# A change to a kernel

A Trainium2 kernel in raw Bass. Each change is traced through the code before it is run; then its result is given, and at the end why.

## The inputs

From the reference program:

~~~python
kernel_name = 'mk_adaln_ffn_d1_seqx_r2_eb3615'
_drawn_inputs = setup_inputs
def setup_inputs(seed: int=0):
    np.random.seed(seed)
    _w = jnp.asarray
    def _rec_inputs():
        import jax
        import jax.numpy as jnp
        _rk = jax.random.key(seed)
        x = -0.0003929 + 0.9999 * jax.random.normal(jax.random.fold_in(_rk, 1), (4, 1024, 512), jnp.float32)
        _lenS = 1024 - jax.random.randint(jax.random.fold_in(_rk, 7), (4,), 0, max(1, 1024 // 4) + 1, jnp.int32)
        _lenS2 = 1024 - jax.random.randint(jax.random.fold_in(_rk, 8), (4,), 0, max(1, 1024 // 4) + 1, jnp.int32)
        itok_B_0_63 = jax.random.randint(jax.random.fold_in(_rk, 11), (4,), 0, 64, jnp.int32)
        return (x, itok_B_0_63)
    x, itok_B_0_63 = _rec_inputs()
    def _L0_cond_setup():
        import jax, jax.numpy as jnp
        import numpy as np
        NUM_CATEGORIES = 64
        INPUT_DIM = 512
        HIDDEN_DIM = 512
        B = 128
        S = 64
        key = jax.random.key(seed)
        kx, kc, kw = jax.random.split(key, 3)
        x = jax.random.normal(kx, (B, S, INPUT_DIM), dtype=jnp.float32)
        cat_ids = jax.random.randint(kc, (B,), 0, NUM_CATEGORIES, dtype=jnp.int32)
        W = 0.02 * jax.random.normal(kw, (NUM_CATEGORIES, INPUT_DIM, HIDDEN_DIM), dtype=jnp.float32)
        b = jnp.zeros((NUM_CATEGORIES, HIDDEN_DIM), dtype=jnp.float32)
        return {'x': x, 'cat_ids': cat_ids, 'W': W, 'b': b}
    _L0_cond_all = _L0_cond_setup()
    _L0_cond_in = {k: v for k, v in _L0_cond_all.items() if k in ('W', 'b')}
    del _L0_cond_all
    def _L0_ffn_setup():
        import math
        import jax, jax.numpy as jnp
        import numpy as np
        B, S, D, F, E = (8, 1024, 512, 2048, 8)
        CAPACITY_FACTOR = 1.0
        key = jax.random.key(seed)
        k1, k2, k3, k4 = jax.random.split(key, 4)
        x = jax.random.normal(k1, (B, S, D), dtype=jnp.float32)
        Wr = jax.random.normal(k2, (D, E), dtype=jnp.float32) * (1.0 / math.sqrt(D))
        W1 = jax.random.normal(k3, (E, D, F), dtype=jnp.float32) * (1.0 / math.sqrt(D))
        W2 = jax.random.normal(k4, (E, F, D), dtype=jnp.float32) * (1.0 / math.sqrt(F))
        return {'x': x, 'Wr': Wr, 'W1': W1, 'W2': W2}
    _L0_ffn_all = _L0_ffn_setup()
    _L0_ffn_in = {k: v for k, v in _L0_ffn_all.items() if k in ('Wr', 'W1', 'W2')}
    del _L0_ffn_all
    return {'x': x, 'itok_B_0_63': itok_B_0_63, 'L0_cond_W': _L0_cond_in['W'], 'L0_cond_b': _L0_cond_in['b'], 'L0_ffn_Wr': _L0_ffn_in['Wr'], 'L0_ffn_W1': _L0_ffn_in['W1'], 'L0_ffn_W2': _L0_ffn_in['W2']}
def setup_inputs(seed=0):
    import zlib
    import numpy as np
    out = dict(_drawn_inputs(seed))
    spreads = {'L0_cond_b': (0.0, 0.1)}
    factors = {}
    for name, (base, spread) in spreads.items():
        noise = np.random.default_rng([zlib.crc32(name.encode()), seed]).standard_normal(out[name].shape)
        drawn = base * np.exp(spread * noise) if base else spread * noise
        out[name] = jnp.asarray(drawn.astype(out[name].dtype))
    for name, factor in factors.items():
        out[name] = (out[name] * factor).astype(out[name].dtype)
    return out
~~~

## The kernel

This version passes the check below. Parts that the changes do not touch are left out, as marked.

~~~python
import concourse.bass as bass
from concourse import mybir
from contextlib import ExitStack
def moe_kernel(nc, x, x_t, cat, cond_w, cond_wt, cond_b, cond_br, w_r, w_1, w_2, out, h_rows):
    f32, f32r = mybir.dt.float32, mybir.dt.float32r
    bf16, f16, u32 = mybir.dt.bfloat16, mybir.dt.float16, mybir.dt.uint32
    ALU = mybir.AluOpType
    ACTF = mybir.ActivationFunctionType
    AX = mybir.AxisListType
    P = 128
    TOKENS, D = x.shape
    E = w_r.shape[1]
    F = w_1.shape[2]
    CATS = cond_w.shape[0]
    BATCH = cat.shape[1]
    CAP = TOKENS // E
    DK = D // P
    CH = 512
    TPC = CH // P
    NCH = TOKENS // CH
    NT = TOKENS // P
    CPB = NCH // BATCH
    SB = CAP // P
    FT = F // P
    QF = CH // P
    QN = F // CH
    HB = 2 * QF
    HI, LO = 0, 1
    TPB = TPC * CPB
    G = 32
    M_TURN = [4, 8, 13, 18]
    M_SUM = [5, 10, 15, 20]
    ROUTE = [6, 11, 16, 21]
    CHOOSE = [8, 13, 18, 23]
    PLACE = [10, 15, 20, 25]
    FILL = [13, 18, 23, 27]
    SPLIT_X = [None, None, (3, 4), (6, 7), (12, 14), (16, 17), (21, 22), (22, 24)]
    SPLIT_W = [None, (4, 4, 5, 5), (11, 11, 12, 13), (16, 17, 18, 19)]
    KEEP_FIRST = 12
    LATE = 3
    EARLY = TOKENS - LATE * P
    BY_TILE = NT - 2 * TPC
    SPLIT_W1 = [NT - 8, NT - 5]
    TURN = {2 * QF - 1: (0, 1), 3 * QF - 1: (2, 3)}
    Q = 6
    SKIP = 2 * TOKENS
    G = 32
    NG = CAP // G
    NQ = P // G
    ctx = ExitStack()
    with ctx:
        def sb(name, shape, dt):
            return ctx.enter_context(nc.sbuf_tensor(name, shape, dt))
        def sem(name):
            return ctx.enter_context(nc.semaphore(name))
        stage = sb("stage", [P, 4, DK, CH], f32)
        with nc.sbuf_tensor("x_more", [P, 2, DK, CH], f32) as x_more:
            pass
        w1s = [sb(f"w1_split{n}", [P, 2, DK, CH], f32r) for n in (1, 0)][::-1]
        w2s = sb("w2_split", [P, 2, 2, DK, CH], f32r)
        xts = sb("xt_split", [P, 4, 2, DK, CH], f32r)
        late_rows = xts[:, 1, :, :, :]
        early_rows = x_more[:, 0, :, :]
        x_in = [stage[:, 2, :, :], stage[:, 3, :, :], x_more[:, 0, :, :], x_more[:, 1, :, :]]
        hts = xts[:, 2:4, :, :, :].rearrange("p c a (h r) n -> p (c a h) r n", r=2)
        rows = sb("rows", [P, 2, TPC, D], f32)
        b_rows = sb("b_rows", [P, BATCH, D], f32)
        select = sb("select", [P, TPB, CAP], bf16)
        logits_t = sb("logits_t", [P, CPB, P], f32)
        m_rows = sb("m_rows", [P, P], f32)
        ident = sb("ident", [P, P], f32)
        iota_c = sb("iota_c", [P, CAP], f16)
        before = sb("before", [P, P], bf16)
        ones = sb("ones", [P, P], bf16)
        wr32 = sb("wr32", [P, DK, G], f32)
# ... lines 76 to 92 left out
        payload = sb("payload", [P, NT, Q], bf16)
        packed = sb("packed", [P, TPB, E, Q], bf16)
        ranks = sb("ranks", [P, TPB, E], f32)
        place_all = sb("place_all", [P, NT], f32)
        drop_f = sb("drop_f", [P, NT], f32)
        drop_all = sb("drop_all", [P, NT], u32)
        table = sb("table", [P, SB, E, Q], f32)
        tok_f = sb("tok_f", [P, E, SB], f32)
        hole = sb("hole", [P, E, SB], f32)
        tok_all = sb("tok_all", [P, E, SB], u32)
        late_rel = sb("late_rel", [P, LATE], f32)
        window = sb("window", [P, LATE], f32)
        window_at = sb("window_at", [P, LATE], mybir.dt.int32)
        late_sel = sb("late_sel", [P, LATE, P], f32r)
        put_all = sb("put_all", [P, E, SB], u32)
        p_low = sb("p_low", [P, E, SB], f32)
        part = sb("part", [P, 1], f32)
        spread_w = sb("spread_w", [P, NQ, NQ, G], f32)
        idx_all = sb("idx_all", [P, E, NG], u32)
        p_all = sb("p_all", [P, E, SB], f32)
        p_cur = sb("p_cur", [P, SB], f32)
        y_ps = ctx.enter_context(nc.psum_tensor("y_ps", [P, SB, D], f32))
        acc_ps = ctx.enter_context(nc.psum_tensor("acc_ps", [P, 2, CH], f32))
        tp_ps = ctx.enter_context(nc.psum_tensor("tp_ps", [P, 2, CH], f32))
        cond_ps = [acc_ps[:, 0, :], acc_ps[:, 1, :], tp_ps[:, 1, :]]
        def cond_bank(n):
            return y_ps[:, 3, :] if n == TPC - 1 else cond_ps[n if n < TPC else (n - TPC) % 3]
# ... lines 120 to 152 left out
        s_rank = sem("rank_done")
        s_sel = sem("select_done")
        s_tab = sem("table_step_done")
        s_dve = sem("vector_chain")
        s_acc = sem("acc_full")
        s_accf = sem("acc_free")
        s_hmid = sem("h_tiles_stored")
        s_hlast = sem("late_h_stored")
        s_zero = sem("early_rows_zeroed")
        s_tok = sem("tokens_ready")
        s_win = sem("windows_ready")
        s_late = sem("late_select_done")
        s_latehi = sem("late_hi_done")
        s_latelo = sem("late_lo_done")
        s_hst = [sem(f"h_stored{n}") for n in range(2)]
        s_xrow = sem("x_rows_loaded")
        s_xfree = sem("x_rows_free")
        s_drop = sem("dropped_rows_written")
        s_idx = sem("tables_ready")
        s_spread = sem("slots_spread")
        s_quart = sem("quarter_tables_ready")
        s_hq = sem("h_quarters_gathered")
        s_hhi = sem("hidden_hi_done")
        s_w1hi = sem("w1_hi_done")
        s_w1lo = sem("w1_lo_done")
        s_w2hi = sem("w2_hi_done")
        s_w2lo = sem("w2_lo_done")
        s_tp = sem("xe_transposed")
        s_xehi = sem("xe_hi_done")
        s_xelo = sem("xe_lo_done")
# ... lines 183 to 189 left out
        A_LOADS = [BATCH, BATCH - 1, 1, 2]
# ... lines 191 to 199 left out
        def _(sp):
            def load_w1(e, q, slot):
                sp.dma_start(stage[:, slot, :, :],
                             w1_v[:, bass.ds(e, 1), :, q * CH:(q + 1) * CH].rearrange("p o k f -> p (o k) f")
                             ).then_inc(s_stage[slot], 16)
            def load_w2(n, slot):
                sp.dma_start(stage[:, 2 + slot, :, :],
                             w2_v[:, bass.ds(n, 1), :, :].rearrange("p o k d -> p (o k) d")
                             ).then_inc(s_stage[2 + slot], 16)
            sp.dma_start(cat_sb[0:1, :], cat).then_inc(s_cat, 16)
            sp.wait_ge(s_cat, 16)
            def load_cat(b):
                return sp.value_load(cat_sb[0:1, b:b + 1], min_val=0, max_val=CATS - 1)
            cats = [load_cat(0)]
            def cond_view(b):
                return cond_w[bass.ds(cats[b], 1), :, :].rearrange("o (k p) h -> p (o k) h", p=P)
            for k in range(DK):
                if k >= 1:
                    sp.dma_start(stage[:, 2, k, :], xt_v[:, k, 0:CH]).then_inc(s_x0[k], 16)
                sp.dma_start(stage[:, 1, k, :], cond_view(0)[:, k, :]).then_inc(s_w0[k], 16)
            def load_cond_wt(b):
                sp.dma_start(stage[:, 0, :, :], cond_wt[bass.ds(cats[b], 1), :, :].rearrange(
                    "o (p k) d -> p (o k) d", p=P)).then_inc(s_stage[0], 16)
            def load_xt(c):
                sp.dma_start(x_in[c % 4], xt_v[:, :, c * CH:(c + 1) * CH]).then_inc(s_xin[c % 4], 16)
            def load_bias_rows(b):
                sp.dma_start(b_rows[:, b, :], cond_br[bass.ds(cats[b], 1), :].to_broadcast([P, D])
                             ).then_inc(s_brow[b], 16)
# ... lines 228 to 236 left out
            def load_next_xt(c):
                sp.wait_ge(s_xlo, DK + 2 * (c - 4))
                sp.wait_ge(s_lt, c - 3)
                load_xt(c)
# ... lines 241 to 247 left out
            def load_cond(b):
                sp.wait_ge(s_wlo, DK * b)
                sp.dma_start(stage[:, 1, :, :], cond_view(b)).then_inc(s_stage[1], 16)
                load_bias_rows(b)
# ... lines 252 to 275 left out
            def load_x_rows(e):
                sp.dma_start(b_rows[:, :, :], x_v[:, bass.ds(e, 1), :, :].rearrange("p o t d -> p (o t) d")
                             ).then_inc(s_xrow, 16)
            def load_later(e, q):
                later = q + 2
                sp.wait_ge(s_w1lo, e * (2 * QN) + 2 * (q + 1))
                load_w1(e + later // QN, later % QN, q % 2)
                sp.wait_ge(s_w2lo, e * (2 * QN) + 2 * (q + 1))
                load_w2(e * QN + later, q % 2)
# ... lines 285 to 299 left out
        def _(pool):
# ... lines 301 to 327 left out
            def gather_early():
                for s in range(SB):
                    pool.indirect_dma_start(
                        out=early_rows[:, s, :], out_offset=None, in_=h_rows[0:EARLY, :],
                        in_offset=bass.IndirectOffsetOnAxis(ap=tok_all[:, 0, s:s + 1], axis=0),
                        bounds_check=EARLY - 1, oob_is_err=False).then_inc(s_hg[s], 16)
            def gather_x(e):
                for s in range(SB):
                    pool.indirect_dma_start(
                        out=rows[:, 1, s, :], out_offset=None, in_=x,
                        in_offset=bass.IndirectOffsetOnAxis(ap=tok_all[:, e, s:s + 1], axis=0),
                        bounds_check=TOKENS - 1, oob_is_err=False).then_inc(s_xg, 16)
            def gather_quarters(e):
                for t in range(NG):
                    pool.indirect_dma_start(
                        out=h_quart[:, t * P:(t + 1) * P], out_offset=None, in_=h_parts,
                        in_offset=bass.IndirectOffsetOnAxis(ap=idx_all[:, e, t:t + 1], axis=0),
                        bounds_check=NQ * TOKENS - 1, oob_is_err=False).then_inc(s_hq, 16)
# ... lines 346 to 361 left out
            for e in range(E):
# ... lines 363 to 368 left out
                for t in range(BATCH):
                    pool.indirect_dma_start(
                        out=out, out_offset=bass.IndirectOffsetOnAxis(ap=drop_all[:, BATCH * e + t:BATCH * e + t + 1],
                                                                      axis=0),
                        in_=b_rows[:, t, :], in_offset=None,
                        bounds_check=TOKENS - 1, oob_is_err=False).then_inc(s_drop, 16)
                for s in range(SB):
                    pool.wait_ge(s_y, SB * e + s + 2)
                    pool.indirect_dma_start(
                        out=out, out_offset=bass.IndirectOffsetOnAxis(ap=put_all[:, e, s:s + 1], axis=0),
                        in_=rows[:, 1, s, :], in_offset=None,
                        bounds_check=TOKENS - 1, oob_is_err=False).then_inc(s_put, 16)
                pool.wait_ge(s_put, 16 * SB * (e + 1))
                pool.wait_ge(s_drop, 16 * BATCH * (e + 1))
                pool.sem_inc(s_xfree, 1)
# ... lines 384 to 386 left out
        def _(act):
            def split_xt(c, h):
                act.wait_ge(s_xin[c % 4], 16 * (c // 4 + (c % 4 > 0)))
                if c >= 4:
                    act.wait_ge(s_acc, TPC * (c - 3))
                ks = slice(2 * h, 2 * h + 2)
                nc.scalar.activation(xts[:, c % 4, HI, ks, :], x_in[c % 4][:, ks, :], ACTF.Copy
                                     ).then_inc(s_xhi, 1)
            def split_first(k):
                act.wait_ge(s_x0[k], 16)
                nc.scalar.activation(xts[:, 0, HI, k, :], stage[:, 2, k, :], ACTF.Copy).then_inc(s_xhi, 1)
            def split_cond(b, k):
                if b == 0:
                    act.wait_ge(s_w0[k], 16)
                else:
                    act.wait_ge(s_stage[1], 16 * b)
                if b >= 2:
                    act.wait_ge(s_acc, TPC * CPB * (b - 1))
                nc.scalar.activation(w2s[:, b % 2, HI, k, :], stage[:, 1, k, :], ACTF.Copy
                                     ).then_inc(s_whi, 1)
            def copy_turned(b):
                act.wait_ge(s_turn, b + 1)
                if b >= 1:
                    act.wait_ge(s_m, b)
                nc.scalar.activation(m_rows[:, :], turn_ps, ACTF.Copy).then_inc(s_turnc, 1)
            def copy_logits(b):
                act.wait_ge(s_mcopy, b + 1)
                act.wait_ge(s_lt, CPB * (b + 1))
                nc.scalar.activation(logits_t[:, :, :].rearrange("p c n -> p (c n)"), logits_ps, ACTF.Identity,
                                     bias=bias_g[:, b:b + 1]).then_inc(s_ltc, 1)
            def exps(b):
                act.wait_ge(s_diff, b + 1)
                nc.scalar.activation(expo[:, :, :], diff[:, :, :], ACTF.Exp).then_inc(s_exp, 1)
            def split_w1(half, stage_count, slot):
                act.wait_ge(s_stage[slot], stage_count)
                ks = slice(2 * half, 2 * half + 2)
                nc.scalar.activation(w1s[slot][:, HI, ks, :], stage[:, slot, ks, :], ACTF.Copy
                                     ).then_inc(s_w1hi, 1)
            def split_w2(half, stage_count, slot):
                act.wait_ge(s_stage[2 + slot], stage_count)
                ks = slice(2 * half, 2 * half + 2)
                nc.scalar.activation(w2s[:, slot, HI, ks, :], stage[:, 2 + slot, ks, :], ACTF.Copy
                                     ).then_inc(s_w2hi, 1)
            act.dma_start(stage[:, 2, 0, :], xt_v[:, 0, 0:CH]).then_inc(s_x0[0], 16)
            for k in range(DK):
                split_first(k)
# ... lines 433 to 435 left out
            for n in range(NT):
                if n in M_TURN:
                    copy_turned(M_TURN.index(n))
                if n in ROUTE:
                    copy_logits(ROUTE.index(n))
                if n in CHOOSE:
                    exps(CHOOSE.index(n))
                for c in range(2, NCH):
                    for h in range(2):
                        if SPLIT_X[c][h] == n:
                            split_xt(c, h)
                for b in range(1, BATCH):
                    for k in range(DK):
                        if SPLIT_W[b][k] == n:
                            split_cond(b, k)
                if n in SPLIT_W1:
                    split_w1(SPLIT_W1.index(n), 16 * (A_LOADS[0] + 1), 0)
            for i in range(LATE):
                act.wait_ge(s_accf, NT - LATE + i + 1)
                nc.scalar.activation(late_rows[:, HI, i, :], rows[:, 1, TPC - LATE + i, :], ACTF.Copy
                                     ).then_inc(s_latehi, 1)
            def split_xe(n, par, k, bank):
                act.wait_ge(s_tp, n + 1)
                nc.scalar.activation(xts[:, par, HI, k, :], bank, ACTF.Copy).then_inc(s_xehi, 1)
            for k in range(DK):
                split_xe(k, 0, k, y_ps[:, k, :])
            with act.Fori(0, E // 2) as pair:
                for par in range(2):
                    for j in range(FT):
                        q, m = j // QF, j % QF
                        tile = pair * (2 * FT) + par * FT + j
                        act.wait_ge(s_acc, NT + 1 + tile)
                        nc.scalar.activation(hts[:, j % HB, HI, :], acc_ps[:, j % 2, :], ACTF.Relu
                                             ).then_inc(s_hhi, 1)
# ... lines 470 to 479 left out
        def _(dve):
            chained = [0]
            def then(ins):
                chained[0] += 1
                ins.then_inc(s_dve, 1)
                dve.wait_ge(s_dve, chained[0])
            def split_xt(c, h):
                dve.wait_ge(s_xhi, DK + 2 * (c - 1) + h + 1)
                ks = slice(2 * h, 2 * h + 2)
                nc.vector.tensor_tensor(xts[:, c % 4, LO, ks, :], x_in[c % 4][:, ks, :],
                                        xts[:, c % 4, HI, ks, :].bitcast(f32), ALU.subtract).then_inc(s_xlo, 1)
            def split_first(k):
                dve.wait_ge(s_xhi, k + 1)
                nc.vector.tensor_tensor(xts[:, 0, LO, k, :], stage[:, 2, k, :],
                                        xts[:, 0, HI, k, :].bitcast(f32), ALU.subtract).then_inc(s_xlo, 1)
            def split_cond(b, k):
                dve.wait_ge(s_whi, DK * b + k + 1)
                nc.vector.tensor_tensor(w2s[:, b % 2, LO, k, :], stage[:, 1, k, :],
                                        w2s[:, b % 2, HI, k, :].bitcast(f32), ALU.subtract).then_inc(s_wlo, 1)
            def copy_m(b):
                dve.wait_ge(s_m, b + 1)
                if b >= 2:
                    dve.wait_ge(s_ltc, b - 1)
                if b == 0:
                    nc.vector.tensor_copy(bias_g[:, :], bias_ps)
                nc.vector.tensor_copy(m32[:, b % 2, :, :].rearrange("p k g -> p (k g)"), m_ps).then_inc(s_mcopy, 1)
            def store_h(c, t):
                n = TPC * c + t
                if t == 0 and c >= 2:
                    dve.wait_ge(s_hst[c % 2], 16 * (c // 2))
                dve.wait_ge(s_acc, n + 1)
                if n % (TPC * CPB) == 0:
                    dve.wait_ge(s_brow[c // CPB], 16)
                nc.vector.tensor_tensor(rows[:, c % 2, t, :], cond_bank(n), b_rows[:, c // CPB, :],
                                        ALU.add).then_inc(s_accf, 1)
            def wide(v):
                return v.unsqueeze(2).to_broadcast([P, TPB, E])
# ... lines 517 to 536 left out
            def place(b):
                tiles = slice(TPB * b, TPB * (b + 1))
                dve.wait_ge(s_exp, b + 1)
                then(nc.vector.tensor_reduce(total[:, :], expo[:, :, :], AX.X, ALU.add))
                then(nc.vector.reciprocal(prob[:, :], total[:, :]))
                then(nc.vector.tensor_copy(payload[:, tiles, 3], prob[:, :]))
                then(nc.vector.tensor_tensor(rest[:, :], prob[:, :], payload[:, tiles, 3], ALU.subtract))
                then(nc.vector.tensor_copy(payload[:, tiles, 4], rest[:, :]))
                then(nc.vector.tensor_tensor(payload[:, tiles, 5], rest[:, :], payload[:, tiles, 4], ALU.subtract))
                if b >= 1:
                    dve.wait_ge(s_tab, b)
                nc.vector.tensor_tensor(packed[:, :, :, :],
                                        onehot[:, :, :].unsqueeze(3).to_broadcast([P, TPB, E, Q]),
                                        payload[:, tiles, :].unsqueeze(2).to_broadcast([P, TPB, E, Q]),
                                        ALU.mult)
                dve.wait_ge(s_rank, b + 1)
                then(nc.vector.tensor_tensor(ranks[:, :, :], rank_ps.rearrange("p (t e) -> p t e", t=TPB),
                                             onehot[:, :, :], ALU.mult))
                then(nc.vector.tensor_reduce(place_all[:, tiles], ranks[:, :, :], AX.X, ALU.add))
                for t in range(TPB):
                    last = nc.vector.tensor_scalar(select[:, t, :], iota_c[:, :], place_all[:, TPB * b + t:TPB * b + t + 1], None,
                                                   ALU.is_equal)
                last.then_inc(s_sel, 1)
            def choose_late():
                late = slice(NT - LATE, NT)
                then(nc.vector.tensor_scalar(window[:, :], base_ps, float(CAP - P), None, ALU.min))
                then(nc.vector.tensor_copy(window_at[:, :], window[:, :]))
                then(nc.vector.tensor_scalar(window_at[:, :], window_at[:, :], CAP - 2, None, ALU.bitwise_and))
                then(nc.vector.tensor_copy(window[:, :], window_at[:, :]))
                dve.sem_inc(s_win, 1)
                then(nc.vector.scalar_tensor_tensor(late_rel[:, :], onehot[:, TPB - LATE:, 0], -float(SKIP),
                                                    place_all[:, late], ALU.mult, ALU.add))
                then(nc.vector.scalar_tensor_tensor(late_rel[:, :], late_rel[:, :], float(SKIP), window[:, :],
                                                    ALU.add, ALU.subtract))
                for i in range(LATE):
                    last = nc.vector.tensor_scalar(late_sel[:, i, :], iota_c[:, 0:P], late_rel[:, i:i + 1], None,
                                                   ALU.is_equal)
                last.then_inc(s_late, 1)
            def split_late(i):
                dve.wait_ge(s_latehi, i + 1)
                nc.vector.tensor_tensor(late_rows[:, LO, i, :], rows[:, 1, TPC - LATE + i, :],
                                        late_rows[:, HI, i, :].bitcast(f32), ALU.subtract).then_inc(s_latelo, 1)
            def split_w1(half, count, slot):
                dve.wait_ge(s_w1hi, count)
                ks = slice(2 * half, 2 * half + 2)
                nc.vector.tensor_tensor(w1s[slot][:, LO, ks, :], stage[:, slot, ks, :],
                                        w1s[slot][:, HI, ks, :].bitcast(f32), ALU.subtract).then_inc(s_w1lo, 1)
            def split_w2(half, count, slot):
                dve.wait_ge(s_w2hi, count)
                ks = slice(2 * half, 2 * half + 2)
                nc.vector.tensor_tensor(w2s[:, slot, LO, ks, :], stage[:, 2 + slot, ks, :],
                                        w2s[:, slot, HI, ks, :].bitcast(f32), ALU.subtract).then_inc(s_w2lo, 1)
            def make_tables():
                by_e = "p s e -> p e s"
                dve.wait_ge(s_tab, BATCH)
                then(nc.vector.tensor_copy(table[:, :, :, :].rearrange("p s e q -> p s (e q)"),
                                           table_ps))
                then(nc.vector.scalar_tensor_tensor(tok_f[:, :, :], table[:, :, :, 0].rearrange(by_e), float(P),
                                                    table[:, :, :, 1].rearrange(by_e), ALU.mult, ALU.add))
                nc.vector.tensor_copy(tok_all[:, :, :], tok_f[:, :, :]).then_inc(s_tok, 1)
                then(nc.vector.scalar_tensor_tensor(drop_f[:, :], payload[:, :, 0], float(P), payload[:, :, 1],
                                                    ALU.mult, ALU.add))
                then(nc.vector.tensor_scalar(place_all[:, :], place_all[:, :], float(CAP), float(SKIP),
                                             ALU.is_lt, ALU.mult))
                then(nc.vector.tensor_tensor(drop_f[:, :], drop_f[:, :], place_all[:, :], ALU.add))
                then(nc.vector.tensor_copy(drop_all[:, :], drop_f[:, :]))
                then(nc.vector.tensor_scalar(hole[:, :, :], table[:, :, :, 2].rearrange(by_e), -float(SKIP),
                                             float(SKIP), ALU.mult, ALU.add))
                then(nc.vector.tensor_tensor(put_all[:, :, :], tok_f[:, :, :], hole[:, :, :], ALU.add))
                then(nc.vector.tensor_tensor(p_low[:, :, :], table[:, :, :, 4].rearrange(by_e),
                                             table[:, :, :, 5].rearrange(by_e), ALU.add))
                nc.vector.tensor_tensor(p_all[:, :, :], table[:, :, :, 3].rearrange(by_e), p_low[:, :, :],
                                        ALU.add).then_inc(s_idx, 1)
            def spread_quarters():
                dve.wait_ge(s_spread, 1)
                nc.vector.tensor_scalar(idx_all[:, :, :].rearrange("p e (s q) -> p q e s", q=NQ), idx_ps, float(NQ),
                                        part[:, 0:1], ALU.mult, ALU.add).then_inc(s_quart, 1)
            for a in range(NQ):
                last = nc.vector.memset(part[a * G:(a + 1) * G, :], float(a))
# ... lines 616 to 620 left out
            for h in range(2):
                split_xt(1, h)
            for n in range(NT):
                store_h(n // TPC, n % TPC)
                if n in M_SUM:
                    copy_m(M_SUM.index(n))
                if n in CHOOSE:
                    choose(CHOOSE.index(n))
                if n in PLACE:
                    place(PLACE.index(n))
                if n == PLACE[-1] + 1:
                    choose_late()
                if n >= NT - LATE:
                    split_late(n - (NT - LATE))
                for c in range(2, NCH):
                    for h in range(2):
                        if SPLIT_X[c][h] == n:
                            split_xt(c, h)
                for b in range(1, BATCH):
                    for k in range(DK):
                        if SPLIT_W[b][k] == n:
                            split_cond(b, k)
                if n in SPLIT_W1:
                    split_w1(SPLIT_W1.index(n), SPLIT_W1.index(n) + 1, 0)
                if n == FILL[-1] + 1:
                    make_tables()
            def split_xe(n, par, k, bank):
                dve.wait_ge(s_xehi, n + 1)
                nc.vector.tensor_tensor(xts[:, par, LO, k, :], bank,
                                        xts[:, par, HI, k, :].bitcast(f32), ALU.subtract).then_inc(s_xelo, 1)
            for k in range(DK):
                split_xe(k, 0, k, y_ps[:, k, :])
            spread_quarters()
            dve.wait_ge(s_idx, 1)
            dve.sem_inc(s_y, 1)
            h_blocks = h_quart.rearrange("p (t j b) -> p b t j", b=DK, j=G)
            def transpose_chunk(k):
                nc.vector.transpose(tp_ps[:, k % 2, :].rearrange("p (t j) -> p t j", j=G), h_blocks[:, k, :, :]
                                    ).then_inc(s_tp, 1)
            with dve.Fori(0, E // 2) as pair:
                for par in range(2):
                    e = pair * 2 + par
                    for j in range(FT):
                        q, m = j // QF, j % QF
                        tile = pair * (2 * FT) + par * FT + j
                        dve.wait_ge(s_hhi, tile + 1)
                        nc.vector.scalar_tensor_tensor(hts[:, j % HB, LO, :], acc_ps[:, j % 2, :], 0.0,
                                                       hts[:, j % HB, HI, :].bitcast(f32), ALU.max, ALU.subtract
                                                       ).then_inc(s_accf, 1)
                        halves = pair * (4 * QN) + 2 * (par * QN + q)
                        if m < 2:
# ... lines 672 to 674 left out
                        if j in TURN:
# ... lines 676 to 679 left out
                            for k in TURN[j]:
                                split_xe(pair * (2 * DK) + (par + 1) * DK + k, 1 - par, k, tp_ps[:, k % 2, :])
                    dve.wait_ge(s_y, e * SB + 1)
                    nc.vector.tensor_copy(p_cur[:, :], p_all[:, bass.ds(e, 1), :].rearrange("p o s -> p (o s)")
                                          ).then_inc(s_pcur, 1)
                    dve.wait_ge(s_pcur, e + 1)
                    dve.wait_ge(s_xg, e * 64 + 64)
                    for s in range(SB):
                        dve.wait_ge(s_f2, e * SB + s + 1)
                        nc.vector.scalar_tensor_tensor(rows[:, 1, s, :], y_ps[:, s, :], p_cur[:, s:s + 1],
                                                       rows[:, 1, s, :], ALU.mult, ALU.add).then_inc(s_y, 1)
        @block.tensor
        def _(pe):
            PARTS = ((HI, HI), (HI, LO), (LO, HI))
            FIRST_PARTS = ((HI, HI), (LO, HI), (HI, LO))
            def m_turn(b):
                pe.wait_ge(s_stage[0], 16 * (b + 1))
                if b == 0:
                    pe.wait_ge(s_const, 16 * (BATCH + 1))
                    pe.wait_ge(s_wr0, 2)
                    pe.wait_ge(s_accf, TPC)
                else:
                    pe.wait_ge(s_mcopy, b)
# ... lines 703 to 707 left out
                for k in range(DK):
                    for g in range(NQ):
                        last = nc.tensor.matmul(turn_ps[g * G:(g + 1) * G, :], wr32[:, k, :],
                                                stage[:, 0, k, g * P:(g + 1) * P], start=(k == 0), stop=(k == DK - 1))
                last.then_inc(s_turn, 1)
            def m_sum(b):
                pe.wait_ge(s_turnc, b + 1)
                nc.tensor.transpose(m_ps, m_rows[:, :], ident[:, :]).then_inc(s_m, 1)
            def route(b):
                pe.wait_ge(s_mcopy, b + 1)
                if b >= 1:
                    pe.wait_ge(s_ltc, b)
                for h in range(CPB):
# ... lines 721 to 723 left out
                    for k in range(DK):
                        for g in range(NQ):
                            last = nc.tensor.matmul(logits_ps[g * G:(g + 1) * G, h * P:(h + 1) * P], m32[:, b % 2, k, :],
                                                    x_in[c % 4][:, k, g * P:(g + 1) * P],
                                                    start=(k == 0), stop=(k == DK - 1))
                    last.then_inc(s_lt, 1)
            def by_token(b):
                pe.wait_ge(s_ltc, b + 1)
                if b >= 1:
                    pe.wait_ge(s_oh, b)
                for c in range(CPB):
                    last = nc.tensor.transpose(turned_ps[:, c, :], logits_t[:, c, :], ident[:, :])
                last.then_inc(s_lg, 1)
            def rank_of(b):
                pe.wait_ge(s_oh, b + 1)
# ... lines 739 to 750 left out
                if b == BATCH - 1:
# ... lines 752 to 755 left out
                    last = nc.tensor.matmul(base_ps, ones[:, :], count[:, b % 2, 0:1].to_broadcast([P, LATE]),
                                            start=False, stop=True)
                last.then_inc(s_rank, 1)
            def fill_table(b):
                pe.wait_ge(s_sel, b + 1)
                for t in range(TPB):
                    for s in range(SB):
                        last = nc.tensor.matmul(table_ps[:, s, :], select[:, t, s * P:(s + 1) * P],
                                                packed[:, t, :, :].rearrange("p e q -> p (e q)"),
                                                start=False, stop=(b, t, s) == (BATCH - 1, TPB - 1, SB - 1))
                last.then_inc(s_tab, 1)
            def open_table():
                nc.tensor.matmul(table_ps.rearrange("p s n -> p (s n)"), ones[:, :], zeros[:, 0:SB * E * Q],
                                 start=True, stop=False)
            def first_tiles():
# ... lines 771 to 784 left out
                for t in range(TPC):
                    for a, w in PARTS:
                        last = nc.tensor.matmul(cond_bank(t), xts[:, 0, a, DK - 1, t * P:(t + 1) * P],
                                                w2s[:, 0, w, DK - 1, :], start=False, stop=(a, w) == (LO, HI))
                    last.then_inc(s_acc, 1)
            def cond_tile(c, t):
                n = TPC * c + t
                if t == 0:
                    pe.wait_ge(s_xlo, DK + 2 * c)
                    pe.wait_ge(s_wlo, DK * (c // CPB + 1))
                pe.wait_ge(s_accf, n - 3 if n < TPC + 3 else n - 2)
                for k in range(DK):
                    for a, w in PARTS:
                        last = nc.tensor.matmul(cond_bank(n), xts[:, c % 4, a, k, t * P:(t + 1) * P],
                                                w2s[:, (c // CPB) % 2, w, k, :],
                                                start=(k == 0 and (a, w) == (HI, HI)),
                                                stop=(k == DK - 1 and (a, w) == (LO, HI)))
                last.then_inc(s_acc, 1)
            def spread(q):
                return nc.tensor.matmul(idx_ps[:, q, :, :].rearrange("p e s -> p (e s)"),
                                        spread_w[:, q, :, :].rearrange("p a g -> p (a g)"),
                                        tok_f[:, :, :].rearrange("p e s -> p (e s)"), start=True, stop=True)
            def spread_all():
                for q in range(NQ):
                    last = spread(q)
                last.then_inc(s_spread, 1)
            def keep_warm(times):
                for _ in range(times):
                    nc.tensor.matmul(acc_ps[:, 1, :], ones[:, :], zeros[:, :], start=True, stop=True)
# ... lines 814 to 818 left out
            for n in range(TPC, NT):
# ... lines 820 to 825 left out
                    m_sum(M_SUM.index(n))
                if n in ROUTE:
                    route(ROUTE.index(n))
                if n in FILL:
                    fill_table(FILL.index(n))
                if n in PLACE:
                    rank_of(PLACE.index(n))
                if n == NT - 3:
                    pe.wait_ge(s_win, 1)
                    at = [pe.value_load(window_at[0:1, i:i + 1], min_val=0, max_val=CAP - P) for i in range(LATE)]
            def by_block(rows_of_tile, k):
                return rows_of_tile.rearrange("p (r b) -> p b r", b=DK)[:, k, :]
            def add_late(i):
                for half in (HI, LO):
                    pe.wait_ge((s_latehi, s_latelo)[half], i + 1)
                    for k in range(DK):
                        nc.tensor.matmul(y_ps[:, k, bass.ds(at[i], P)], by_block(late_rows[:, half, i, :], k),
                                         late_sel[:, i, :], start=(i == 0 and half == HI), stop=False,
                                         skip_group_check=True)
            def add_early(s):
                pe.wait_ge(s_hg[s], 16)
                for k in range(DK):
                    last = nc.tensor.matmul(y_ps[:, k, s * P:(s + 1) * P], by_block(early_rows[:, s, :], k),
                                            ident[:, :], start=False, stop=(s == SB - 1), is_transpose=True,
                                            skip_group_check=True)
                    if s == SB - 1:
                        last.then_inc(s_tp, 1)
            pe.wait_ge(s_late, 1)
            pe.wait_ge(s_tok, 1)
            add_late(0)
            add_late(1)
            add_early(0)
            add_early(1)
            add_late(2)
            add_early(2)
            add_early(3)
            spread_all()
            with pe.Fori(0, E // 2) as pair:
                for par in range(2):
                    def second(q):
                        pe.wait_ge(s_w2lo, pair * (4 * QN) + 2 * (par * QN + q + 1))
                        if q == 0:
                            pe.wait_ge(s_y, pair * (2 * SB) + par * SB + 1)
                        pe.wait_ge(s_accf, NT + pair * (2 * FT) + par * FT + QF * (q + 1))
                        for s in range(SB):
                            for jj in range(QF):
                                j = q * QF + jj
                                for a, w in PARTS:
                                    last = nc.tensor.matmul(y_ps[:, s, :], hts[:, j % HB, a, s * P:(s + 1) * P],
# ... lines 875 to 877 left out
                            if q == QN - 1:
                                last.then_inc(s_f2, 1)
                    for j in range(FT):
                        slot, jj = (j // QF) % 2, j % QF
                        tile = pair * (2 * FT) + par * FT + j
                        if jj == 0:
                            pe.wait_ge(s_w1lo, pair * (4 * QN) + 2 * (par * QN + j // QF + 1))
                        pe.wait_ge(s_accf, NT - 1 + tile)
                        for k in range(DK):
                            if j == 0:
                                pe.wait_ge(s_xehi, pair * (2 * DK) + par * DK + k + 1)
                            for w, a in PARTS if j else FIRST_PARTS:
                                if j == 0 and a == LO:
                                    pe.wait_ge(s_xelo, pair * (2 * DK) + par * DK + k + 1)
                                last = nc.tensor.matmul(acc_ps[:, j % 2, :], w1s[slot][:, w, k, jj * P:(jj + 1) * P],
                                                        xts[:, par, a, k, :],
                                                        start=(k == 0 and (w, a) == (HI, HI)),
                                                        stop=(k == DK - 1 and (w, a) == (PARTS if j else FIRST_PARTS)[-1]))
                        last.then_inc(s_acc, 1)
                        if jj == QF - 1 and j // QF >= 1:
                            second(j // QF - 1)
                    second(QN - 1)
def kernel(**inputs):
# ... lines 901 to 903 left out
    def blocks_last(a):
        a = np.asarray(a)
        return np.swapaxes(a.reshape(*a.shape[:-1], -1, 128), -1, -2).reshape(a.shape)
# ... lines 907 to 922 left out
    args = [nc.dram_tensor(n, a.shape, mybir.dt.from_np(a.dtype), kind="ExternalInput").ap()
            for n, a in arrays.items()]
    out = nc.dram_tensor("out", x.shape, mybir.dt.float32, kind="ExternalOutput").ap()
    h_rows = nc.dram_tensor("h_rows", x.shape, mybir.dt.float32).ap()
# ... lines 927 to 930 left out
~~~

## The check

Each version is built for the chip and then run in the instruction-level simulator with its race detector on. The run must end, and the outputs must be finite and agree with the reference within bounds. A version can fail by a data race, a semaphore race, a deadlock, NaN or inf, wrong values, a read of memory that it has not written, or a refusal by the build. The simulator fills memory that was never written with NaN and refuses most reads of bytes that still belong to an earlier tile.

## Change 1, to the kernel above

~~~diff
--- before.py
+++ after.py
@@ -37,10 +37,10 @@
     SPLIT_X = [None, None, (3, 4), (6, 7), (12, 14), (16, 17), (21, 22), (22, 24)]
     SPLIT_W = [None, (4, 4, 5, 5), (11, 11, 12, 13), (16, 17, 18, 19)]
     KEEP_FIRST = 12
-    LATE = 3
+    LATE = 4
     EARLY = TOKENS - LATE * P
     BY_TILE = NT - 2 * TPC
-    SPLIT_W1 = [NT - 8, NT - 5]
+    SPLIT_W1 = [NT - 8, NT - 4]
     TURN = {2 * QF - 1: (0, 1), 3 * QF - 1: (2, 3)}
     Q = 6
     SKIP = 2 * TOKENS
@@ -58,9 +58,11 @@
             pass
         w1s = [sb(f"w1_split{n}", [P, 2, DK, CH], f32r) for n in (1, 0)][::-1]
         w2s = sb("w2_split", [P, 2, 2, DK, CH], f32r)
+        with nc.sbuf_tensor("xt_first", [P, 2, DK, CH], f32), \
+                nc.sbuf_tensor("late_parts", [P, 3, LATE, D], bf16) as late_parts:
+            pass
         xts = sb("xt_split", [P, 4, 2, DK, CH], f32r)
-        late_rows = xts[:, 1, :, :, :]
-        early_rows = x_more[:, 0, :, :]
+        early_rows, late_rest = x_more[:, 0, :, :], x_more[:, 1, :, :]
         x_in = [stage[:, 2, :, :], stage[:, 3, :, :], x_more[:, 0, :, :], x_more[:, 1, :, :]]
         hts = xts[:, 2:4, :, :, :].rearrange("p c a (h r) n -> p (c a h) r n", r=2)
         rows = sb("rows", [P, 2, TPC, D], f32)
@@ -102,8 +104,8 @@
         tok_all = sb("tok_all", [P, E, SB], u32)
         late_rel = sb("late_rel", [P, LATE], f32)
         window = sb("window", [P, LATE], f32)
-        window_at = sb("window_at", [P, LATE], mybir.dt.int32)
-        late_sel = sb("late_sel", [P, LATE, P], f32r)
+        window_at = sb("window_at", [1, LATE], mybir.dt.int32)
+        late_sel = sb("late_sel", [P, LATE, P], bf16)
         put_all = sb("put_all", [P, E, SB], u32)
         p_low = sb("p_low", [P, E, SB], f32)
         part = sb("part", [P, 1], f32)
@@ -162,8 +164,8 @@
         s_tok = sem("tokens_ready")
         s_win = sem("windows_ready")
         s_late = sem("late_select_done")
-        s_latehi = sem("late_hi_done")
-        s_latelo = sem("late_lo_done")
+        s_part = [sem(f"late_part{n}_done") for n in range(3)]
+        s_rest = sem("late_rest_done")
         s_hst = [sem(f"h_stored{n}") for n in range(2)]
         s_xrow = sem("x_rows_loaded")
         s_xfree = sem("x_rows_free")
@@ -448,12 +450,25 @@
                     for k in range(DK):
                         if SPLIT_W[b][k] == n:
                             split_cond(b, k)
-                if n in SPLIT_W1:
+                if n == SPLIT_W1[0]:
                     split_w1(SPLIT_W1.index(n), 16 * (A_LOADS[0] + 1), 0)
+            def late_first(i):
+                act.wait_ge(s_accf, NT - LATE + i + 1)
+                nc.scalar.activation(late_parts[:, 0, i, :], rows[:, 1, TPC - LATE + i, :], ACTF.Copy
+                                     ).then_inc(s_part[0], 1)
+            def late_second(i):
+                act.wait_ge(s_rest, i + 1)
+                nc.scalar.activation(late_parts[:, 1, i, :], late_rest[:, i, :], ACTF.Copy
+                                     ).then_inc(s_part[1], 1)
             for i in range(LATE):
-                act.wait_ge(s_accf, NT - LATE + i + 1)
-                nc.scalar.activation(late_rows[:, HI, i, :], rows[:, 1, TPC - LATE + i, :], ACTF.Copy
-                                     ).then_inc(s_latehi, 1)
+                if i == 1:
+                    split_w1(1, 16 * (A_LOADS[0] + 1), 0)
+                if i == LATE - 1:
+                    late_second(i - 1)
+                late_first(i)
+                if 1 <= i < LATE - 1:
+                    late_second(i - 1)
+            late_second(LATE - 1)
             def split_xe(n, par, k, bank):
                 act.wait_ge(s_tp, n + 1)
                 nc.scalar.activation(xts[:, par, HI, k, :], bank, ACTF.Copy).then_inc(s_xehi, 1)
@@ -560,10 +575,7 @@
             def choose_late():
                 late = slice(NT - LATE, NT)
                 then(nc.vector.tensor_scalar(window[:, :], base_ps, float(CAP - P), None, ALU.min))
-                then(nc.vector.tensor_copy(window_at[:, :], window[:, :]))
-                then(nc.vector.tensor_scalar(window_at[:, :], window_at[:, :], CAP - 2, None, ALU.bitwise_and))
-                then(nc.vector.tensor_copy(window[:, :], window_at[:, :]))
-                dve.sem_inc(s_win, 1)
+                nc.vector.tensor_copy(window_at[0:1, :], window[0:1, :]).then_inc(s_win, 1)
                 then(nc.vector.scalar_tensor_tensor(late_rel[:, :], onehot[:, TPB - LATE:, 0], -float(SKIP),
                                                     place_all[:, late], ALU.mult, ALU.add))
                 then(nc.vector.scalar_tensor_tensor(late_rel[:, :], late_rel[:, :], float(SKIP), window[:, :],
@@ -572,10 +584,15 @@
                     last = nc.vector.tensor_scalar(late_sel[:, i, :], iota_c[:, 0:P], late_rel[:, i:i + 1], None,
                                                    ALU.is_equal)
                 last.then_inc(s_late, 1)
-            def split_late(i):
-                dve.wait_ge(s_latehi, i + 1)
-                nc.vector.tensor_tensor(late_rows[:, LO, i, :], rows[:, 1, TPC - LATE + i, :],
-                                        late_rows[:, HI, i, :].bitcast(f32), ALU.subtract).then_inc(s_latelo, 1)
+            def late_remainder(i):
+                dve.wait_ge(s_part[0], i + 1)
+                nc.vector.tensor_tensor(late_rest[:, i, :], rows[:, 1, TPC - LATE + i, :], late_parts[:, 0, i, :],
+                                        ALU.subtract).then_inc(s_rest, 1)
+            def late_third(i):
+                dve.wait_ge(s_part[1], i + 1)
+                dve.wait_ge(s_rest, i + 1)
+                nc.vector.tensor_tensor(late_parts[:, 2, i, :], late_rest[:, i, :], late_parts[:, 1, i, :],
+                                        ALU.subtract).then_inc(s_part[2], 1)
             def split_w1(half, count, slot):
                 dve.wait_ge(s_w1hi, count)
                 ks = slice(2 * half, 2 * half + 2)
@@ -586,7 +603,7 @@
                 ks = slice(2 * half, 2 * half + 2)
                 nc.vector.tensor_tensor(w2s[:, slot, LO, ks, :], stage[:, 2 + slot, ks, :],
                                         w2s[:, slot, HI, ks, :].bitcast(f32), ALU.subtract).then_inc(s_w2lo, 1)
-            def make_tables():
+            def make_tokens():
                 by_e = "p s e -> p e s"
                 dve.wait_ge(s_tab, BATCH)
                 then(nc.vector.tensor_copy(table[:, :, :, :].rearrange("p s e q -> p s (e q)"),
@@ -594,6 +611,8 @@
                 then(nc.vector.scalar_tensor_tensor(tok_f[:, :, :], table[:, :, :, 0].rearrange(by_e), float(P),
                                                     table[:, :, :, 1].rearrange(by_e), ALU.mult, ALU.add))
                 nc.vector.tensor_copy(tok_all[:, :, :], tok_f[:, :, :]).then_inc(s_tok, 1)
+            def make_tables():
+                by_e = "p s e -> p e s"
                 then(nc.vector.scalar_tensor_tensor(drop_f[:, :], payload[:, :, 0], float(P), payload[:, :, 1],
                                                     ALU.mult, ALU.add))
                 then(nc.vector.tensor_scalar(place_all[:, :], place_all[:, :], float(CAP), float(SKIP),
@@ -630,8 +649,14 @@
                     place(PLACE.index(n))
                 if n == PLACE[-1] + 1:
                     choose_late()
+                if n == FILL[-1]:
+                    make_tokens()
+                if n > NT - LATE:
+                    late_third(n - (NT - LATE) - 1)
                 if n >= NT - LATE:
-                    split_late(n - (NT - LATE))
+                    late_remainder(n - (NT - LATE))
+                if n == NT - 1:
+                    late_third(LATE - 1)
                 for c in range(2, NCH):
                     for h in range(2):
                         if SPLIT_X[c][h] == n:
@@ -642,14 +667,13 @@
                             split_cond(b, k)
                 if n in SPLIT_W1:
                     split_w1(SPLIT_W1.index(n), SPLIT_W1.index(n) + 1, 0)
-                if n == FILL[-1] + 1:
-                    make_tables()
             def split_xe(n, par, k, bank):
                 dve.wait_ge(s_xehi, n + 1)
                 nc.vector.tensor_tensor(xts[:, par, LO, k, :], bank,
                                         xts[:, par, HI, k, :].bitcast(f32), ALU.subtract).then_inc(s_xelo, 1)
             for k in range(DK):
                 split_xe(k, 0, k, y_ps[:, k, :])
+            make_tables()
             spread_quarters()
             dve.wait_ge(s_idx, 1)
             dve.sem_inc(s_y, 1)
@@ -835,21 +859,20 @@
                     at = [pe.value_load(window_at[0:1, i:i + 1], min_val=0, max_val=CAP - P) for i in range(LATE)]
             def by_block(rows_of_tile, k):
                 return rows_of_tile.rearrange("p (r b) -> p b r", b=DK)[:, k, :]
-            def add_late(i):
-                for half in (HI, LO):
-                    pe.wait_ge((s_latehi, s_latelo)[half], i + 1)
+            def add_late(i, parts=range(3), ends=False):
+                for part in parts:
+                    pe.wait_ge(s_part[part], i + 1)
                     for k in range(DK):
-                        nc.tensor.matmul(y_ps[:, k, bass.ds(at[i], P)], by_block(late_rows[:, half, i, :], k),
-                                         late_sel[:, i, :], start=(i == 0 and half == HI), stop=False,
-                                         skip_group_check=True)
+                        last = nc.tensor.matmul(y_ps[:, k, bass.ds(at[i], P)], by_block(late_parts[:, part, i, :], k),
+                                                late_sel[:, i, :], start=(i == 0 and part == 0), stop=ends,
+                                                skip_group_check=True)
+                        if ends:
+                            last.then_inc(s_tp, 1)
             def add_early(s):
                 pe.wait_ge(s_hg[s], 16)
                 for k in range(DK):
-                    last = nc.tensor.matmul(y_ps[:, k, s * P:(s + 1) * P], by_block(early_rows[:, s, :], k),
-                                            ident[:, :], start=False, stop=(s == SB - 1), is_transpose=True,
-                                            skip_group_check=True)
-                    if s == SB - 1:
-                        last.then_inc(s_tp, 1)
+                    nc.tensor.matmul(y_ps[:, k, s * P:(s + 1) * P], by_block(early_rows[:, s, :], k), ident[:, :],
+                                     start=False, stop=False, is_transpose=True, skip_group_check=True)
             pe.wait_ge(s_late, 1)
             pe.wait_ge(s_tok, 1)
             add_late(0)
@@ -858,7 +881,9 @@
             add_early(1)
             add_late(2)
             add_early(2)
+            add_late(LATE - 1, (0, 1))
             add_early(3)
+            add_late(LATE - 1, (2,), True)
             spread_all()
             with pe.Fori(0, E // 2) as pair:
                 for par in range(2):
~~~

### Trace

1. Hunks in order.
 - Constants: `LATE` 3→4, so `EARLY` 3712→3584; `SPLIT_W1` becomes [24, 28].
 - `late_parts` [P,3,4,512] bf16 is placed behind a 16 KiB spacer, then both are freed before `xts`; `late_rest = x_more[:, 1]`.
 - `window_at` becomes [1,4]; `late_sel` becomes bf16.
 - `s_latehi`/`s_latelo` become `s_part[0..2]` and `s_rest`.
 - ACT: `late_first`, `late_second`, and the second `split_w1` moved among them.
 - DVE: `choose_late` drops the even mask; `late_remainder` and `late_third` replace `split_late`; `make_tokens` moves to n=27; `make_tables` moves behind `split_xe`.
 - PE: three bf16 passes per late tile, with the `s_tp` increments moved from `add_early(3)` to the last `add_late`.

2. Sizes: TOKENS=4096, D=512, E=8, CAP=512, NT=32, NCH=8, TPC=4, CPB=2, TPB=8, BATCH=4. `TPC - LATE` is 0, so the late tiles are `rows[:, 1, 0..3]`, tiles 28 to 31, chunk 7. `onehot[:, TPB - LATE:, 0]` takes tiles 4..7 of the last batch, which is 4 columns and matches `late_rel`. Shapes agree.

3. Where does `late_parts` lie? The spacer is 2·4·512·4 = 16384 bytes and `late_parts` 3·4·512·2 = 12288. With stack reuse, it covers bytes 16384 to 28672 of `xts`, which lie in `xts[:, 1]` (16384 to 32768). The last user there is chunk 5, tiles 20 to 23. `late_first(0)` waits `s_accf` ≥ 29; `store_h(28)` needs `s_acc` ≥ 29, and the Trainium skill (TensorE) says matmuls complete in program order, so tiles 20..23 have been read. The next writer of `xts[:, 1]` is `split_xe` with `1 - par` inside the loop, after PE has run all late adds. The first `split_xe` calls write `xts[:, 0]`. No overlap in time.

4. Where does `late_rest` lie? `x_more` shares its 16 KiB with `w1_split1`, that is `w1s[1]`; `x_more[:, 1]` is `x_in[3]` and the LO half of `w1s[1]`. Could x of chunk 7 still be read at n=28? `split_xt(7, ·)` runs at n=22 and 24. The PE's `route(3)` is at n=21, before tile 28 in PE order, and `store_h(28)` waits for tile 28. Tile 28 itself waits `s_xlo` for both halves of chunk 7 in `cond_tile`. So the readers are finished. The later write of `w1s[1]` LO is DVE work in the loop, after `late_third(3)`, which has waited `s_part[1]` ≥ 4, the last ACT read. Ordered.

5. Does the new ACT/DVE handshake end?
 - ACT order: F0; split_w1(1), F1, S0; F2, S1; S2, F3; S3.
 - DVE n=28: store 28, R0 needs F0 (`s_accf` 29, met), then `split_w1(1, 2, 0)` needs `s_w1hi` 2. ACT issues that before F1, needing only a DMA count. Closed.
 - n=29: store 29 lets F1 run (`s_accf` 30); S0 needs `s_rest` 1 from R0; T0 needs S0; R1 needs F1. Closed.
 - n=30: store 30, F2 (31), S1 (`s_rest` 2), T1, R2. It follows the same pattern.
 - n=31: store 31; T2 needs S2 (`s_rest` 3, from R2 at n=30); R3 needs F3 (`s_accf` 32); T3 needs S3 (`s_rest` 4). No cycle.
 ACT's `n` loop now splits only half 0 at 24; DVE still does halves at 24 and 28 with counts 1 and 2. Each new semaphore has one incrementing engine in order.

6. RAW on one engine: `late_third` waits `s_rest` before reading `late_rest`; `late_remainder` reads `rows` after F via `s_part[0]`. In `choose_late`, `window` is closed by `then`, and nothing rewrites it after `window_at` is copied. `s_win` rides on that copy itself; PE at n=29 waits for it, and `choose_late` ran at DVE n=26. Row 0 is all that `value_load` reads.

7. Is an odd window legal, the mask being gone? The output is fp32 in PSUM, so an odd column is still a multiple of 4 bytes. `at` ≤ 384 and 384+128 = 512 stays in one bank. The operands are now bf16 on both sides, so the fp32r pair in the old form does not remain. Values: with base 100 the window is 100, and a tile's ranks 100..227 map to 0..127. With base 450 the window is 384; kept ranks 450..511 map to 66..127 and dropped ranks reach at least 128, matching nothing. Non-members sit near 8192. Three bf16 parts carry 8 bits each, enough for fp32. `base_ps` columns are built partly in left-out lines of `rank_of`; the printed matmul broadcasts over `LATE`.

8. PSUM accumulation: `start` is true only for i=0, part=0, once per bank k. It clears the bank's bits; later matmuls and fp32 transposes overwrite clear columns and add on set ones, per the Trainium skill (PSUM). The four `add_early` calls cover all 512 columns. The rule that transposes never accumulate is for 1- or 2-byte elements; `early_rows` and `ident` are fp32. Final `add_late(3, (2,), True)` increments `s_tp` once per k, k=0..3, after every other write to bank k. ACT's `split_xe(k)` waits k+1, and PE by then writes only later banks or `idx_ps`.

9. `make_tokens` at n=27 waits `s_tab` 4. PE's `fill_table(3)` sits at n=27 and needs `s_sel` 4 from `place(3)` at DVE n=25. Nothing there needs DVE past 27, except `cond_tile`'s `s_accf` ≥ n−2, which is smaller. The table bank is read before `add_late` overwrites `y_ps`, since PE waits `s_tok`, which follows the table copy.

10. `make_tables` now runs after `split_xe`. It reads SBUF only: `payload`, `place_all`, `table`, `tok_f`. `late_rel` took `place_all` earlier, before it is overwritten. `spread_all` needs `tok_f`, closed by `s_tok`. `s_idx` precedes the `s_y` increment. Does anything needed for `split_xe` wait on `s_idx`? The printed gather for early rows uses `tok_all` and the `s_hmid`/`s_zero` path; its waits are left out.

11. Removed waits: `s_latehi`/`s_latelo` appear only in replaced printed lines. Overwriting `rows[:, 1]` by `gather_x(0)` is guarded in left-out Pool lines. A guard on `s_y` or `s_idx` would now lie after `late_remainder(3)`. The store split by `LATE` is also left out; tiles from `BY_TILE`=24 suggest per-tile stores, but that is not shown.

12. Forecast: no printed line breaks. The riskiest new access is `late_rest` in `x_more[:, 1]`, closed by `dve.wait_ge(s_acc, n + 1)` in `store_h(28)` for earlier readers and, as to ACT's reads of it, by `s_part[1]` for later writers. Left-out `LATE` arithmetic is the residual risk. A pass is expected.

Verdict before the run: it passes the check (chance of passing: 83 in 100).

### Result

The version passed the check. It also gave the right result on a Trainium2 chip.

## Why change 1 passed

A near version failed with a data race:

~~~text
RaceCondition: Single-core race (core 0)
WRITE(xt_split) without proper synchronization with prior op READ(late_parts) which is PE instruction #852, but this WRITE is only synchronized with PE instructions through #851.
Prior Instruction I-3326 :  PE Matmult out=[dt.float32@y_ps_set:R[PE_tmp_3303][[2048, 128], [1, 128]]] in=[dt.bfloat16@late_sel_set+384:[[512, 128], [1, 128]], dt.bfloat16@late_parts_set+5634:[[6144, 128], [4, 128]]] start_tensor_calc=False stop_tensor_calc=True tile_size=(128, 128) tile_position=(0, 0)  update:S[xe_transposed]++1
[cut]
~~~

From that version to this one:

~~~diff
--- before.py
+++ after.py
@@ -59,5 +59,6 @@
         w1s = [sb(f"w1_split{n}", [P, 2, DK, CH], f32r) for n in (1, 0)][::-1]
         w2s = sb("w2_split", [P, 2, 2, DK, CH], f32r)
-        with nc.sbuf_tensor("late_parts", [P, 3, LATE, D], bf16) as late_parts:
+        with nc.sbuf_tensor("xt_first", [P, 2, DK, CH], f32), \
+                nc.sbuf_tensor("late_parts", [P, 3, LATE, D], bf16) as late_parts:
             pass
         xts = sb("xt_split", [P, 4, 2, DK, CH], f32r)
~~~

The tightest place is the reuse of `late_parts` bytes by `xts`. Each of the four matmuls of `add_late(LATE - 1, (2,), True)`, k=0..3, increments `s_tp`. Count k+1 lets ACT run `split_xe(k)`, then DVE, both writing `xts[:, 0]`, while matmuls for larger k still read `late_parts`. One increment thus frees bank k of `y_ps`, not the whole of `late_parts`.

The spacer `nc.sbuf_tensor("xt_first", [P, 2, DK, CH], f32)` takes 16384 bytes, so `late_parts` lies at bytes 16384 to 28671, inside `xts[:, 1]`. The first later writes there come in the loop, through `1 - par`: ACT's HI half, whose call stands in left-out lines, and DVE's LO half, after `dve.wait_ge(s_hhi, tile + 1)`. That chain passes ACT's `s_acc` wait on a loop matmul, and the Trainium skill (TensorE) has matmuls complete in program order.

In the near version the spacer is absent and `late_parts` covers bytes 0 to 12287. The read at element 5634 is part 2, tile 3, k=2, around byte 11268. The message says the write is synchronised only through PE #851. The part of it that is printed does not name the writing instruction; likely it is DVE's `split_xe` for k=1, whose LO half covers bytes 10240 to 12287. The deciding rule, from code and message: a count that frees one bank does not order reads made by later matmuls.

The trace in hindsight. The forecast was right. Step 3 decided it: it places `late_parts` at bytes 16384 to 28672 and notes that the first `split_xe` calls write `xts[:, 0]`, which closes the very overlap the near version had. It did not connect this with the per-k `s_tp` increments of step 8, and step 12 ranked `late_rest` as riskiest instead. Step 8 leaves out that PE may also write `acc_ps`, another bank, for the loop's tile 0 while ACT still reads later banks of `y_ps`. Steps 9 (where the table bank lies), 10 (early gather waits) and 11 (guards on `rows[:, 1]`, tile stores) rested on left-out lines, as did the `base_ps` remark in step 7. The pass leaves no failure from these in the simulator run, and the chip run gave the right result.

To carry over. When a scratch tensor shares bytes with a buffer that is refilled as per-bank increments arrive, check that the refilled bytes are not read by matmuls issued after the increment being waited on.
